# A change to a kernel

A Trainium2 kernel in raw Bass. Each change is traced through the code before it is run; then its result is given, and at the end why.

## The kernel

This version passes the check below. Parts that the changes do not touch are left out, as marked.

~~~python
from contextlib import ExitStack
import concourse.bass as bass
from concourse import mybir
F32 = mybir.dt.float32
F32R = mybir.dt.float32r
BF16 = mybir.dt.bfloat16
I32 = mybir.dt.int32
ALU = mybir.AluOpType
ACT = mybir.ActivationFunctionType
AX = mybir.AxisListType
P = 128
B, S, D = 2, 256, 512
T = B * S
NT = T // P
NC = D // P
SKV = 512
NH, DH = 32, 128
NP = NH // 2
# ... lines 19 to 21 left out
NE, RK, NR = 8, 16, 15
RA = P + NR + 1
EPS_LN, EPS_RMS = 1e-5, 1e-6
ROUND = 12582912.0
MID = 128.0
QMIN, QMAX = 0.0, 255.0
U1 = 2 * NH
def decoder_layer(nc, x, ctx_t, wk, wq, wv, wo, bk, bq, bv, bo, gk, gq, qscal, ra_w, base_b, router_b, bm_w,
                  expert_map, out):
    st = ExitStack()
    with st:
        def sem(name):
            return st.enter_context(nc.semaphore(name))
# ... lines 35 to 46 left out
        def here(name, shape, dt, at=None):
            return place(name, shape, dt, at)[0]
# ... lines 49 to 68 left out
        ident = here("ident", [P, P], F32)
        ident_b = here("ident_b", [P, P], BF16)
# ... lines 71 to 76 left out
        mhalf = here("mhalf", [P, NT], F32)
# ... lines 78 to 84 left out
        stats = here("stats", [P, NT, 6], F32)
        mv = here("mv", [P, NT, 2], F32)
        vare = here("vare", [P, NT], F32)
        rstd = here("rstd", [P, NT], F32)
        sc = here("sc", [P, 8], F32)
# ... lines 90 to 97 left out
        KS = T * 4
        x_res = here("x_res", [P, NT, D], F32, k_at)
        ctx_f = here("ctx_f", [P, B * NC, SKV], F32, k_at + 4 * KS)
        ctx_q = here("ctx_q", [P, B * NC, SKV], BF16, k_at + 12 * KS)
        ra_f = here("ra_f", [P, NC * RA], F32, k_at + 16 * KS)
        bm_f = here("bm_f", [P, D], F32, k_at + 18 * KS)
        bo_b = here("bo_b", [P, D], F32, k_at + 19 * KS)
        bb_b = here("bb_b", [P, D], F32, k_at + 20 * KS)
        rb_b = here("rb_b", [P, NR], F32, k_at + 21 * KS)
        em_i = here("em_i", [P, NR], I32, k_at + 21 * KS + 64)
        qs_b = here("qs_b", [P, 4], F32, k_at + 21 * KS + 128)
        xn = here("xn", [P, NT, D], F32, q_at)
        q1 = here("q1", [P, NT, D], BF16, q_at + 4 * KS)
        q1t = here("q1t", [P, NT, NC, P], BF16, q_at + 6 * KS)
        corr = here("corr", [P, B, SKV], F32, q_at + 8 * KS)
        hw = here("hw", [P, NT, P], F32, q_at + 10 * KS)
        ones_b = here("ones_b", [P, P], BF16, q_at + 11 * KS)
        small_at = q_at + 12 * KS
        emf = here("emf", [P, NR], F32, small_at)
        onehot = here("onehot", [P, NE, NR], F32, small_at + 128)
        logit = here("logit", [P, NT, NR], F32, small_at + 1024)
        pr = here("pr", [P, NT, NR], F32, small_at + 1536)
        top8 = here("top8", [P, NT, 8], F32, small_at + 2048)
        cut = here("cut", [P, NT, NR], F32, small_at + 2304)
# ... lines 122 to 128 stand in the diff
        ra_lo = here("ra_lo", [P, NC * RA], F32R, vl_at)
        bm_hi = here("bm_hi", [P, D], F32R, kh_at)
        bm_lo = here("bm_lo", [P, D], F32R, kl_at)
        hwt_hi = here("hwt_hi", [P, NT, P], F32R, qh_at)
        hwt_lo = here("hwt_lo", [P, NT, P], F32R, ql_at)
        acc = [bank(f"acc{t}", [P, D]) for t in range(NT)]
# ... lines 135 to 139 left out
        p_flat = [p_v[:].rearrange("p a b -> p (a b)"), p_s[:].rearrange("p a b -> p (a b)"),
# ... lines 141 to 151 left out
        w_hi_done = sem("w_hi_done")
        w_lo_dve = sem("w_lo_dve")
# ... lines 154 to 176 left out
        o_hi_done = sem("o_hi_done")
        o_lo_done = sem("o_lo_done")
        v_ready = sem("v_ready")
        v_hi_done = sem("v_hi_done")
        v_lo_done = sem("v_lo_done")
# ... lines 182 to 211 stand in the diff
        t_hwlo = sem("t_hwlo")
        t_y = sem("t_y")
        t_out = sem("t_out")
        def head(a, h):
            return a[:, bass.ds(h, 1), :].rearrange("p a t -> p (a t)")
# ... lines 217 to 224 left out
        def _(sp):
            for t in range(NT):
                sp.dma_start(xin[:, t, :], x[t]).then_inc(x_landed[t], 16)
            for r in range(4):
                sp.dma_start(raw[:, r, :], wk[r]).then_inc(w_landed[r], 16)
            for dst, src in ((bk_c, bk), (bq_c, bq), (bv_c, bv), (g_c, gk), (gq_c, gq)):
                sp.dma_start(dst[:], src).then_inc(const_landed, 16)
            def load_heads(w, i, before):
                for r in range(4):
                    sp.wait_ge(w_lo_dve, before + 4 * i + r - 3)
# ... lines 235 to 240 left out
            def load_wv(pair, c, n):
                sp.dma_start(raw[:, n, :], wv[bass.ds(2 * pair + c, 1)].rearrange("a p n -> (a p) n")
                             ).then_inc(w_landed[n], 16)
            def load_wo(h):
                sp.dma_start(raw[:, 1, :], wo[bass.ds(h, 1)].rearrange("a p n -> (a p) n")
                             ).then_inc(w_landed[1], 16)
            for n in range(4):
                sp.wait_ge(w_lo_dve, U1 - 3 + n if n < 2 else U1 + n - 1)
                load_wv(n // 2, n % 2, n % 2)
            def pair_loads(p):
                for j in range(4):
                    if isinstance(p, int) and j < 2:
                        sp.wait_ge(w_lo_dve, U1 + 3 + j)
                    else:
                        sp.wait_ge(w_lo_pool, 4 * p + j - 1)
                    if j % 2:
                        load_wo(2 * p + j // 2)
# ... lines 258 to 296 stand in the diff
                pe.wait_ge(t_lo, 1)
            hi = ra_hi[:].rearrange("p (c n) -> p c n", c=NC)
            lo = ra_lo[:].rearrange("p (c n) -> p c n", c=NC)
            tt = slice(t * P, (t + 1) * P)
            dst = acc[t][:, 0:RA]
            for c in range(NC):
                pe.matmul(dst, xnt_hi[:, c, tt], hi[:, c, :], start=(c == 0), stop=False)
                pe.matmul(dst, xnt_hi[:, c, tt], lo[:, c, :], start=False, stop=False)
                mm = pe.matmul(dst, xnt_lo[:, c, tt], hi[:, c, :], start=False, stop=(c == NC - 1))
            mm.then_inc(t_ra, 1)
        def base_out(pe, t):
# ... lines 308 to 314 stand in the diff
                for c in range(NC):
                    pe.matmul(dst, xnt_hi[:, c, tt], hi[:, c, :], start=(g == 0 and c == 0), stop=False,
                              skip_group_check=True)
                    pe.matmul(dst, xnt_hi[:, c, tt], lo[:, c, :], start=False, stop=False, skip_group_check=True)
                    pe.matmul(dst, xnt_lo[:, c, tt], hi[:, c, :], start=False, stop=False, skip_group_check=True)
        @block.tensor
        def _(pe):
            pe.wait_ge(consts_made, 1)
            for t in range(NT):
                pe.wait_ge(ln_done, t + 1)
                for c in range(NC):
                    mm = pe.transpose(acc[t][:, c * P:(c + 1) * P], xin[:, t, c * P:(c + 1) * P], ident[:])
                mm.then_inc(xt_ready, 1)
            def project(i, r, before):
# ... lines 329 to 334 left out
                for c in range(NC):
                    pe.matmul(acc[n][:], hi[:, c, :], xnt_hi[:, c, :], start=(c == 0), stop=False)
                    pe.matmul(acc[n][:], lo[:, c, :], xnt_hi[:, c, :], start=False, stop=False)
                    mm = pe.matmul(acc[n][:], hi[:, c, :], xnt_lo[:, c, :], start=False, stop=(c == NC - 1))
                mm.then_inc(proj_ready, 1)
            def sum_squares(sums, dst, n):
                pe.wait_ge(summed, n)
                for t in range(NT):
                    mm = pe.matmul(dst[:, t:t + 1], sums[:, t * P:(t + 1) * P], ones[:, 0:1],
# ... lines 344 to 362 left out
            def scores(h, b):
# ... lines 364 to 369 left out
                for a in range(2):
# ... lines 371 to 373 left out
                    mm = pe.matmul(p_s[:, a, :], q_hi[:, qa], k_lo[:, kb], start=False, stop=True)
                mm.then_inc(scores_ready, 1)
            def transpose_probs(s, b):
                pe.wait_ge(p_normed, s + 1)
                for m in range(2):
                    for a in range(2):
                        mm = pe.transpose(p_t[:, m, a * P:(a + 1) * P],
                                          probs[:, b, a, m * P:(m + 1) * P], ident[:])
                mm.then_inc(pt_ready, 1)
            def v_tile(pair, t, par, by, split):
# ... lines 384 to 390 left out
                for c in range(NC):
                    pe.matmul(p_v[:, t % 2, :], xnt_hi[:, c, tt], hi[:, c, :], start=(c == 0), stop=False)
                    pe.matmul(p_v[:, t % 2, :], xnt_hi[:, c, tt], lo[:, c, :], start=False, stop=False)
                    mm = pe.matmul(p_v[:, t % 2, :], xnt_lo[:, c, tt], hi[:, c, :], start=False,
                                   stop=(c == NC - 1))
                if t % 2:
                    mm.then_inc(v_ready, 1)
            def project_out(h, b, first, last):
                if b == 0:
                    pe.wait_ge(o_lo_done, h + 1)
                    pe.wait_ge(w_lo_pool, 2 * h + 2)
                for t in (2 * b, 2 * b + 1):
                    tt = slice(t * P, (t + 1) * P)
                    pe.matmul(acc[t][:], o_hi[:, tt], wo_hi[:], start=first, stop=False, skip_group_check=True)
# ... lines 405 to 411 stand in the diff
                pe.wait_ge(pt_lo_done, s + 1)
                for m in range(2):
                    cols = slice(hin * DH, (hin + 1) * DH)
                    vh, vl = v_hi[:, par, 2 * b + m, cols], v_lo[:, par, 2 * b + m, cols]
# ... lines 416 to 418 left out
                    mm = pe.matmul(dst, vh, pt_lo[:, m, :], start=False, stop=(m == 1))
                mm.then_inc(pv_done, 1)
            def pair(p, par, first=False, last=False):
                for j in range(4):
                    b = j % 2
                    h = 2 * p + j // 2
                    s = 2 * h + b
                    if not (last and j == 3):
                        scores(h + b, 1 - b)
                    transpose_probs(s, b)
                    if not last:
                        if first:
                            v_tile(p + 1, j, 1 - par, w_lo_dve, U1 + 4)
                        else:
# ... lines 433 to 438 stand in the diff
            v_tile(0, 0, 0, w_lo_dve, U1 + 2)
            v_tile(0, 1, 0, w_lo_dve, U1 + 2)
            scores(0, 0)
            sum_squares(acc_q, p_flat[2], U1)
            v_tile(0, 2, 0, w_lo_dve, U1 + 2)
            v_tile(0, 3, 0, w_lo_dve, U1 + 2)
            pe.wait_ge(ssq_out, 2)
            pair(0, 0, first=True)
            with pe.Fori(0, (NP - 2) // 2) as i:
# ... lines 448 to 488 stand in the diff
                pe.matmul(y, hwt_hi[:, t, :], bm_lo[:], start=False, stop=True, skip_group_check=True
                          ).then_inc(t_y, 1)
        @block.scalar
        def _(act):
            for t in range(NT):
                act.wait_ge(xt_ready, t + 1)
                act.copy(xnt_hi[:, :, t * P:(t + 1) * P], acc[t][:].rearrange("p (c n) -> p c n", c=NC)
                         ).then_inc(xt_hi, 1)
            def weights_hi(i, r, before, landed):
# ... lines 498 to 501 left out
                act.copy(w_hi[:, r % 2, 0:NC * DH], raw[:, r, :]).then_inc(w_hi_done, 1)
# ... lines 503 to 562 left out
            def pair(p, par, last=False):
                for j in range(4):
                    b = j % 2
                    h = 2 * p + j // 2
                    s = 2 * h + b
                    if b == 0 and not (isinstance(h, int) and h == 0):
                        act.wait_ge(pv_done, 2 * h)
                        act.activation(o_hi[:], p_o[:], ACT.Identity, bias=column(bv_c, h - 1)
                                       ).then_inc(o_hi_done, 1)
                    if b == 0 and not (last and j == 2):
                        act.wait_ge(scores_ready, 2 * h + 2)
                        split_k_hi(h + 1)
                        split_q_hi(h + 1)
                    act.wait_ge(pt_ready, s + 1)
                    act.copy(pt_hi[:], p_t[:]).then_inc(pt_hi_done, 1)
                    if not (last and j == 3):
                        exps(h + b, 1 - b)
                    if b == 1 and not last:
                        v_half_hi(p + 1, j // 2, 1 - par)
                    if b == 1:
                        act.wait_ge(w_landed[1], 16 * (NH // 2 + 3 + 2 * p + j // 2))
                        if not (isinstance(h, int) and h == 0):
                            act.wait_ge(wo_used, h)
# ... lines 586 to 591 stand in the diff
                pair(2 * i + 2, 0)
# ... lines 593 to 621 stand in the diff
            pool.memset(ident[:], 0.0).then_inc(made, 1)
            pool.memset(mhalf[:], -0.5).then_inc(made, 1)
            pool.memset(ones[:], 1.0).then_inc(made, 1)
            pool.memset(acc_k[:], 0.0).then_inc(made, 1)
            pool.memset(acc_q[:], 0.0).then_inc(made, 1)
            pool.wait_ge(made, 5)
# ... lines 628 to 634 left out
            pool.tensor_copy(ident_b[:], ident[:]).then_inc(consts_made, 1)
            def add_square(i, r, before, sums):
# ... lines 637 to 640 left out
                pool.tensor_tensor(sums[:], sums[:], square[:, r % 2, :], ALU.add).then_inc(summed, 1)
# ... lines 642 to 647 left out
            pool.tensor_tensor(rk_t[:], ssq[:], mhalf[:], ALU.pow).then_inc(rms_pow, 1)
# ... lines 649 to 653 left out
            def chunk_lo(dst, hi, slot, n):
                pool.wait_ge(w_hi_done, U1 + n + 1)
                pool.tensor_tensor(dst, raw[:, slot, :], hi, ALU.subtract).then_inc(w_lo_pool, 1)
# ... lines 657 to 659 left out
            def split_kq_lo(h):
                pool.wait_ge(kq_hi, 2 * h + 1)
                pool.tensor_tensor(k_lo[:], head(k_all, h), k_hi[:], ALU.subtract).then_inc(kq_lo, 1)
                pool.wait_ge(kq_hi, 2 * h + 2)
                pool.tensor_tensor(q_lo[:], head(q_all, h), q_hi[:], ALU.subtract).then_inc(kq_lo, 1)
            pool.wait_ge(ssq_out, 2)
            pool.tensor_tensor(rq_t[:], ssq[:], mhalf[:], ALU.pow).then_inc(rms_pow, 1)
            def pair(p, par, last=False):
                for j in range(4):
                    h = 2 * p + j // 2
                    if j % 2 == 0 and not (last and j == 2):
                        split_kq_lo(h + 1)
                    if j % 2:
# ... lines 673 to 692 stand in the diff
            def link(ins):
                nonlocal links
                links += 1
                ins.then_inc(chain, 1)
                dve.wait_ge(chain, links)
            def variance(src, t, ready):
                link(dve.bn_stats(stats[:, t, :], src))
                link(dve.bn_aggr(mv[:, t, :], stats[:, t, :]))
                dve.tensor_scalar(vare[:, t:t + 1], mv[:, t, 1:2], EPS_LN, None, ALU.add).then_inc(ready, 1)
            for t in range(NT):
                dve.wait_ge(x_landed[t], 16)
                variance(xin[:, t, :], t, ln_var)
                if t >= 1:
                    dve.wait_ge(gpow, t)
                    dve.tensor_scalar(xin[:, t - 1, :], xin[:, t - 1, :], mv[:, t - 1, 0:1], rstd[:, t - 1:t],
                                      ALU.subtract, ALU.mult).then_inc(ln_done, 1)
            dve.wait_ge(gpow, NT)
            dve.tensor_scalar(xin[:, NT - 1, :], xin[:, NT - 1, :], mv[:, NT - 1, 0:1], rstd[:, NT - 1:NT],
                              ALU.subtract, ALU.mult).then_inc(ln_done, 1)
            for t in range(NT):
                dve.wait_ge(xt_hi, t + 1)
                tt = slice(t * P, (t + 1) * P)
                dve.tensor_tensor(xnt_lo[:, :, tt], acc[t][:].rearrange("p (c n) -> p c n", c=NC),
                                  xnt_hi[:, :, tt], ALU.subtract).then_inc(xt_lo, 1)
# ... lines 717 to 760 left out
            def slot_norm(h, b):
                s = 2 * h + b
                dve.wait_ge(exp_done, 2 * s + 2)
                dve.reciprocal(rinv[:, b, :], rsum[:, b, :]).then_inc(rinv_done, 1)
# ... lines 765 to 768 left out
            def v_half_lo(pair, e, par):
                dve.wait_ge(v_hi_done, 2 * pair + e + 1)
                dve.tensor_tensor(v_lo[:, par, 2 * e:2 * e + 2, :], p_v[:], v_hi[:, par, 2 * e:2 * e + 2, :],
                                  ALU.subtract).then_inc(v_lo_done, 1)
            def out_lo(h):
                dve.wait_ge(o_hi_done, h + 1)
                dve.scalar_tensor_tensor(out=o_lo[:], in0=p_o[:], scalar=column(bv_c, h), in1=o_hi[:],
                                         op0=ALU.add, op1=ALU.subtract).then_inc(o_lo_done, 1)
# ... lines 777 to 782 left out
            dve.tensor_tensor(k_lo[:], k_all[:, 0, :], k_hi[:], ALU.subtract).then_inc(kq_lo, 1)
            dve.tensor_tensor(q_lo[:], q_all[:, 0, :], q_hi[:], ALU.subtract).then_inc(kq_lo, 1)
# ... lines 785 to 787 left out
            v_half_lo(0, 0, 0)
            mean_squares(p_flat[2], 2)
            first_pairs_lo(3)
            dve.wait_ge(rms_pow, 2)
# ... lines 792 to 798 stand in the diff
                    s = 2 * h + b
                    end = last and j == 3
                    if not end:
# ... lines 802 to 915 stand in the diff
    import numpy as np
    from concourse import bacc
    from concourse.bass_utils import run_bass_kernel_spmd
    a = {k: np.asarray(v) for k, v in inputs.items()}
    def per_head(w):
        return np.ascontiguousarray(w.reshape(NC, P, NH, DH).transpose(2, 1, 0, 3)).reshape(NH, P, NC * DH)
# ... lines 922 to 958 left out
~~~

## The check

Each version is built for the chip and then run in the instruction-level simulator with its race detector on. The run must end, and the outputs must be finite and agree with the reference within bounds. A version can fail by a data race, a semaphore race, a deadlock, NaN or inf, wrong values, a read of memory that it has not written, or a refusal by the build. The simulator fills memory that was never written with NaN and refuses most reads of bytes that still belong to an earlier tile.

## Change 1, to the kernel above

~~~diff
--- before.py
+++ after.py
@@ -122,7 +122,10 @@
         kept = here("kept", [P, NT, NR], F32, small_at + 2560)
         spread = here("spread", [P, NT, NE, NR], F32, small_at + 3072)
         gate = here("gate", [P, NT, NE], F32, small_at + 5120)
-        fsm = here("fsm", [P, NT, 4], F32, small_at + 5376)
+        fsm = here("fsm", [P, 3 * NT], F32, small_at + 5376)
+        cs = here("cs", [P, NT], F32, small_at + 5888)
+        cm = here("cm", [P, NT], F32, small_at + 5952)
+        cb = here("cb", [P, NT], F32, small_at + 6016)
         rsd = here("rsd", [P, NT], F32, small_at + 5632)
         qc = here("qc", [P, 8], F32, small_at + 5760)
         ra_hi = here("ra_hi", [P, NC * RA], F32R, vh_at)
@@ -182,30 +185,36 @@
         wo_used = sem("wo_used")
         tail_landed = [sem(f"tail_landed{n}") for n in range(8)]
         stored = sem("stored")
+        quarter = sem("quarter")
         chain = sem("chain")
-        t_xres = sem("t_xres")
+        xb_done = sem("xb_done")
+        t_acc = sem("t_acc")
+        t_ones = sem("t_ones")
         t_ctxq = sem("t_ctxq")
-        t_ones = sem("t_ones")
         t_col = sem("t_col")
         t_corr = sem("t_corr")
-        t_x1 = sem("t_x1")
         t_var = sem("t_var")
         t_pow = sem("t_pow")
+        t_coef = sem("t_coef")
         t_lin = sem("t_lin")
-        t_xn = sem("t_xn")
         t_q1 = sem("t_q1")
         t_q1t = sem("t_q1t")
         t_q1t_out = sem("t_q1t_out")
+        t_rsd = sem("t_rsd")
         t_qq = sem("t_qq")
+        t_tmp = sem("t_tmp")
         t_x2 = sem("t_x2")
+        t_xn = sem("t_xn")
+        t_xbb = sem("t_xbb")
         t_hi = sem("t_hi")
         t_lo = sem("t_lo")
         t_x3t = sem("t_x3t")
         t_x3hi = sem("t_x3hi")
         t_x3lo = sem("t_x3lo")
         t_ra = sem("t_ra")
-        t_nmax = sem("t_nmax")
+        t_sub = sem("t_sub")
         t_exp = sem("t_exp")
+        t_onehot = sem("t_onehot")
         t_hw = sem("t_hw")
         t_hwt = sem("t_hwt")
         t_hwhi = sem("t_hwhi")
@@ -258,39 +267,65 @@
                     else:
                         load_wv(p + 2, j // 2, 0)
             pair_loads(0)
-            with sp.Fori(1, 12) as p:
+            with sp.Fori(1, 11) as p:
                 pair_loads(p)
             sp.wait_ge(scores_ready, 2 * 22)
             sp.dma_start(qs_b[:], qscal.partition_broadcast(P)).then_inc(tail_landed[0], 16)
-            sp.dma_start(ctx_f[:], ctx_t).then_inc(tail_landed[1], 16)
+            half_ctx = B * NC // 2
+            sp.dma_start(ctx_f[:, 0:half_ctx, :], ctx_t[:, 0:half_ctx, :]).then_inc(tail_landed[1], 16)
+            pair_loads(11)
+            sp.dma_start(ctx_f[:, half_ctx:, :], ctx_t[:, half_ctx:, :]).then_inc(tail_landed[1], 16)
+            pair_loads(12)
             sp.dma_start(ra_f[:], ra_w).then_inc(tail_landed[2], 16)
             sp.dma_start(bo_b[:], bo.partition_broadcast(P)).then_inc(tail_landed[3], 16)
             for t in range(NT):
                 sp.dma_start(x_res[:, t, :], x[t]).then_inc(tail_landed[3], 16)
+            pair_loads(13)
             sp.dma_start(bm_f[:], bm_w).then_inc(tail_landed[4], 16)
             sp.dma_start(bb_b[:], base_b.partition_broadcast(P)).then_inc(tail_landed[5], 16)
             sp.dma_start(rb_b[:], router_b.partition_broadcast(P)).then_inc(tail_landed[6], 16)
             sp.dma_start(em_i[:], expert_map.partition_broadcast(P)).then_inc(tail_landed[7], 16)
-            with sp.Fori(12, NP) as p:
-                pair_loads(p)
+            pair_loads(14)
+            pair_loads(15)
             for t in range(NT):
                 sp.wait_ge(t_out, t + 1)
                 sp.dma_start(out[t], xn[:, t, :]).then_inc(stored, 16)
             sp.wait_ge(stored, 16 * NT)
+        def column_sums(pe, b):
+            pe.wait_ge(t_ctxq, 2 * (b + 1))
+            if b == 0:
+                pe.wait_ge(t_ones, 1)
+            else:
+                pe.wait_ge(t_corr, 1)
+            for c in range(NC):
+                mm = pe.matmul(p_flat[0], ones_b[:], ctx_q[:, b * NC + c, :], start=(c == 0), stop=(c == NC - 1))
+            mm.then_inc(t_col, 1)
+        def start_product(pe, t):
+            if t >= 2:
+                pe.wait_ge(t_tmp, t - 1)
+            pe.matmul(p_flat[t % 2], ident[:], corr[:, t // 2, :], start=True, stop=False)
+        def transpose_q1(pe, t):
+            pe.wait_ge(t_q1, t + 1)
+            if t >= 2:
+                pe.wait_ge(t_tmp, t - 1)
+            for c in range(NC):
+                mm = pe.transpose(p_flat[2 + t % 2].bitcast(BF16)[:, c * P:(c + 1) * P],
+                                  q1[:, t, c * P:(c + 1) * P], ident_b[:])
+            mm.then_inc(t_q1t, 1)
         def quant_product(pe, t):
-            b = t // 2
             pe.wait_ge(t_q1t_out, t + 1)
-            pe.wait_ge(t_x1, t + 1)
-            if t == 0:
-                pe.wait_ge(t_corr, 2)
             for c in range(NC):
-                pe.matmul(acc[t][:], q1t[:, t, c, :], ctx_q[:, b * NC + c, :], start=(c == 0), stop=(c == NC - 1))
-            if t >= 2:
-                pe.wait_ge(t_x2, t - 1)
+                pe.matmul(p_flat[t % 2], q1t[:, t, c, :], ctx_q[:, t // 2 * NC + c, :], start=False,
+                          stop=(c == NC - 1))
             for c in range(NC):
-                mm = pe.matmul(p_flat[t % 2][:, 0:1], q1t[:, t, c, :], ones_b[:, 0:1],
+                mm = pe.matmul(p_flat[2 + t % 2][:, 511:512], q1t[:, t, c, :], ones_b[:, 0:1],
                                start=(c == 0), stop=(c == NC - 1))
             mm.then_inc(t_qq, 1)
+        def transpose_x3(pe, t):
+            pe.wait_ge(t_xn, t + 1)
+            for c in range(NC):
+                mm = pe.transpose(acc[t][:, c * P:(c + 1) * P], xn[:, t, c * P:(c + 1) * P], ident[:])
+            mm.then_inc(t_x3t, 1)
         def low_rank(pe, t):
             pe.wait_ge(t_x3lo, t + 1)
             if t == 0:
@@ -308,7 +343,7 @@
             tt = slice(t * P, (t + 1) * P)
             if t == 0:
                 pe.wait_ge(w_lo_pool, NS)
-                pe.wait_ge(t_x2, NT)
+                pe.wait_ge(t_tmp, NT)
             for g in range(2):
                 hi, lo = pair_parts(g)
                 dst = p_flat[t][:, g * PW:(g + 1) * PW]
@@ -405,7 +440,9 @@
                     pe.matmul(acc[t][:], o_lo[:, tt], wo_hi[:], start=False, stop=False, skip_group_check=True)
                     mm = pe.matmul(acc[t][:], o_hi[:, tt], wo_lo[:], start=False, stop=last,
                                    skip_group_check=True)
-                if b == 1:
+                    if last:
+                        mm.then_inc(t_acc, 1)
+                if b == 1 and not last:
                     mm.then_inc(wo_used, 1)
             def probs_v(h, hin, b, par):
                 s = 2 * h + b
@@ -433,6 +470,12 @@
                             v_tile(p + 1, j, 1 - par, w_lo_pool, 4 * p - 1)
                     if not (first and j < 2):
                         project_out(h - 1, b, first=(first and j >= 2), last=False)
+                    if last:
+                        pe.wait_ge(xb_done, j + 1)
+                        pe.matmul(acc[j][:], ident[:], x_res[:, j, :], start=False, stop=False,
+                                  skip_group_check=True)
+                        if j == 3:
+                            column_sums(pe, 0)
                     if j == 0:
                         pe.wait_ge(v_lo_done, 2 * p + 2)
                     probs_v(h, j // 2, b, par)
@@ -448,41 +491,41 @@
                 pair(2 * i + 1, 1)
                 pair(2 * i + 2, 0)
             pair(NP - 1, 1, last=True)
+            column_sums(pe, 1)
             project_out(NH - 1, 0, False, True)
             project_out(NH - 1, 1, False, True)
-            pe.wait_ge(t_ones, 1)
-            for b in range(B):
-                pe.wait_ge(t_ctxq, 2 * (b + 1))
-                for c in range(NC):
-                    mm = pe.matmul(p_flat[b], ones_b[:], ctx_q[:, b * NC + c, :], start=(c == 0), stop=(c == NC - 1))
-                mm.then_inc(t_col, 1)
-            for t in range(NT):
-                pe.wait_ge(t_q1, t + 1)
-                if t >= 2:
-                    pe.wait_ge(t_q1t_out, t - 1)
-                for c in range(NC):
-                    mm = pe.transpose(p_flat[2 + t % 2].bitcast(BF16)[:, c * P:(c + 1) * P],
-                                      q1[:, t, c * P:(c + 1) * P], ident_b[:])
-                mm.then_inc(t_q1t, 1)
-                if t >= 1:
-                    quant_product(pe, t - 1)
-            quant_product(pe, NT - 1)
-            for t in range(NT):
-                pe.wait_ge(t_xn, NT + t + 1)
-                for c in range(NC):
-                    mm = pe.transpose(acc[t][:, c * P:(c + 1) * P], xn[:, t, c * P:(c + 1) * P], ident[:])
-                mm.then_inc(t_x3t, 1)
-                if t >= 1:
-                    low_rank(pe, t - 1)
-            low_rank(pe, NT - 1)
-            for t in range(NT):
-                base_out(pe, t)
-            for t in range(NT):
-                pe.wait_ge(t_hw, t + 1)
-                pe.transpose(acc[t][:, 0:P], hw[:, t, :], ident[:]).then_inc(t_hwt, 1)
+            pe.wait_ge(t_corr, 2)
+            start_product(pe, 0)
+            start_product(pe, 1)
+            transpose_q1(pe, 0)
+            transpose_q1(pe, 1)
+            quant_product(pe, 0)
+            quant_product(pe, 1)
+            transpose_q1(pe, 2)
+            start_product(pe, 2)
+            transpose_q1(pe, 3)
+            start_product(pe, 3)
+            quant_product(pe, 2)
+            quant_product(pe, 3)
+            transpose_x3(pe, 0)
+            transpose_x3(pe, 1)
+            low_rank(pe, 0)
+            base_out(pe, 0)
+            transpose_x3(pe, 2)
+            low_rank(pe, 1)
+            base_out(pe, 1)
+            transpose_x3(pe, 3)
+            low_rank(pe, 2)
+            low_rank(pe, 3)
+            base_out(pe, 2)
+            base_out(pe, 3)
+            pe.wait_ge(t_hw, 1)
+            for t in range(NT):
+                mm = pe.transpose(acc[0][:, t * P:(t + 1) * P], hw[:, t, :], ident[:])
+            mm.then_inc(t_hwt, 1)
             pe.wait_ge(t_lo, 2)
-            for t in range(NT):
-                pe.wait_ge(t_hwlo, t + 1)
+            pe.wait_ge(t_hwlo, 1)
+            for t in range(NT):
                 y = p_flat[t]
                 pe.matmul(y, hwt_hi[:, t, :], bm_hi[:], start=False, stop=False, skip_group_check=True)
                 pe.matmul(y, hwt_lo[:, t, :], bm_hi[:], start=False, stop=False, skip_group_check=True)
@@ -586,6 +629,9 @@
                         act.copy(wo_hi[:], raw[:, 1, :]).then_inc(w_hi_done, 1)
                     else:
                         pair_weights_hi(0, par, j // 2, 3 + 2 * p + j // 2)
+                    if last and j == 1:
+                        act.wait_ge(tail_landed[2], 16)
+                        act.copy(ra_hi[:], ra_f[:]).then_inc(t_hi, 1)
             pair(0, 0)
             with act.Fori(0, (NP - 2) // 2) as i:
                 pair(2 * i + 1, 1)
@@ -593,29 +639,61 @@
             pair(NP - 1, 1, last=True)
             act.wait_ge(pv_done, NS)
             act.activation(o_hi[:], p_o[:], ACT.Identity, bias=bv_c[:, NH - 1:NH]).then_inc(o_hi_done, 1)
-            act.wait_ge(tail_landed[2], 16)
-            act.copy(ra_hi[:], ra_f[:]).then_inc(t_hi, 1)
-            act.wait_ge(tail_landed[4], 16)
-            act.copy(bm_hi[:], bm_f[:]).then_inc(t_hi, 1)
-            for t in range(NT):
-                act.wait_ge(t_xn, t + 1)
-                act.activation(xn[:, t, :], xn[:, t, :], ACT.Identity, bias=qs_b[:, 1:2], scale=qc[:, 0:1]
+            def column_part(b):
+                act.wait_ge(t_col, b + 1)
+                act.activation(corr[:, b, :], p_flat[0], ACT.Identity, scale=qc[:, 3:4], bias=qc[:, 6:7]
+                               ).then_inc(t_corr, 1)
+            def linear(t):
+                act.wait_ge(t_coef, t // 2 + 1)
+                act.activation(xn[:, t, :], acc[t][:], ACT.Identity, scale=cs[:, t:t + 1], bias=cb[:, t:t + 1]
                                ).then_inc(t_lin, 1)
-            for t in range(NT):
+            def q1_out(t):
                 act.wait_ge(t_q1t, t + 1)
                 act.copy(q1t[:, t, :, :].rearrange("p c n -> p (c n)"), p_flat[2 + t % 2].bitcast(BF16)[:, 0:D]
                          ).then_inc(t_q1t_out, 1)
-            for t in range(NT):
+            def scaled(t):
+                act.wait_ge(t_qq, t + 1)
+                act.activation(rsd[:, t:t + 1], p_flat[2 + t % 2][:, 511:512], ACT.Copy, scale=qc[:, 5:6]
+                               ).then_inc(t_rsd, 1)
+                act.wait_ge(t_rsd, t + 1)
+                act.activation(xn[:, t, :], p_flat[t % 2], ACT.Identity, scale=qc[:, 2:3], bias=rsd[:, t:t + 1]
+                               ).then_inc(t_tmp, 1)
+            def normalise(t):
+                act.wait_ge(t_coef, 3 + t)
+                act.activation(xn[:, t, :], x_res[:, t, :], ACT.Identity, scale=rstd[:, t:t + 1],
+                               bias=cb[:, t:t + 1]).then_inc(t_xn, 1)
+            def x3_hi(t):
                 act.wait_ge(t_x3t, t + 1)
                 act.copy(xnt_hi[:, :, t * P:(t + 1) * P], acc[t][:].rearrange("p (c n) -> p c n", c=NC)
                          ).then_inc(t_x3hi, 1)
-            for t in range(NT):
-                act.wait_ge(t_nmax, t + 1)
-                act.activation(pr[:, t, :], logit[:, t, :], ACT.Exp, bias=fsm[:, t, 0:1], accum_out=fsm[:, t, 1:2]
-                               ).then_inc(t_exp, 1)
-            for t in range(NT):
-                act.wait_ge(t_hwt, t + 1)
-                act.copy(hwt_hi[:, t, :], acc[t][:, 0:P]).then_inc(t_hwhi, 1)
+            column_part(0)
+            column_part(1)
+            act.wait_ge(tail_landed[4], 16)
+            act.copy(bm_hi[:], bm_f[:]).then_inc(t_hi, 1)
+            for t in (0, 1):
+                linear(t)
+            for t in (0, 1):
+                q1_out(t)
+            for t in (2, 3):
+                linear(t)
+            for t in (0, 1):
+                scaled(t)
+            for t in (2, 3):
+                q1_out(t)
+            scaled(2)
+            normalise(0)
+            scaled(3)
+            normalise(1)
+            x3_hi(0)
+            normalise(2)
+            x3_hi(1)
+            normalise(3)
+            x3_hi(2)
+            x3_hi(3)
+            act.wait_ge(t_sub, 1)
+            act.activation(pr[:], logit[:], ACT.Exp).then_inc(t_exp, 1)
+            act.wait_ge(t_hwt, 1)
+            act.copy(hwt_hi[:].rearrange("p t n -> p (t n)"), acc[0][:]).then_inc(t_hwhi, 1)
         @block.gpsimd
         def _(pool):
             made = sem("made")
@@ -673,20 +751,37 @@
                         chunk_lo(wo_lo[:], wo_hi[:], 1, 4 + 4 * p + j)
                     else:
                         pair_chunk_lo(par, j // 2, 0, 4 + 4 * p + j)
+                    if last:
+                        if j == 0:
+                            pool.memset(ones_b[:], 1.0).then_inc(t_ones, 1)
+                            pool.wait_ge(tail_landed[3], 16 * (NT + 1))
+                        pool.tensor_tensor(x_res[:, j, :], x_res[:, j, :], bo_b[:], ALU.add).then_inc(xb_done, 1)
             pair(0, 0)
             with pool.Fori(0, (NP - 2) // 2) as i:
                 pair(2 * i + 1, 1)
                 pair(2 * i + 2, 0)
             pair(NP - 1, 1, last=True)
-            pool.memset(ones_b[:], 1.0).then_inc(t_ones, 1)
             pool.wait_ge(t_hi, 1)
             pool.tensor_tensor(ra_lo[:], ra_f[:], ra_hi[:], ALU.subtract).then_inc(t_lo, 1)
+            for g in range(2):
+                pool.wait_ge(t_var, g + 1)
+                pool.tensor_tensor(rstd[:, 2 * g:2 * g + 2], vare[:, 2 * g:2 * g + 2], mhalf[:, 0:2], ALU.pow
+                                   ).then_inc(t_pow, 1)
             pool.wait_ge(t_hi, 2)
             pool.tensor_tensor(bm_lo[:], bm_f[:], bm_hi[:], ALU.subtract).then_inc(t_lo, 1)
-            for t in range(2 * NT):
-                pool.wait_ge(t_var, t + 1)
-                pool.tensor_tensor(rstd[:, t % NT:t % NT + 1], vare[:, t % NT:t % NT + 1],
-                                   mhalf[:, 0:1], ALU.pow).then_inc(t_pow, 1)
+            pool.wait_ge(tail_landed[7], 16)
+            pool.tensor_copy(emf[:], em_i[:]).then_inc(made, 1)
+            pool.wait_ge(made, 6)
+            for e in range(NE):
+                ins = pool.tensor_scalar(onehot[:, e, :], emf[:], float(e), None, ALU.is_equal)
+            ins.then_inc(t_onehot, 1)
+            for t in range(NT):
+                pool.wait_ge(t_var, 3 + t)
+                pool.tensor_tensor(rstd[:, t:t + 1], vare[:, t:t + 1], mhalf[:, 0:1], ALU.pow).then_inc(t_pow, 1)
+            pool.wait_ge(tail_landed[5], 16)
+            for t in range(NT):
+                pool.wait_ge(t_xn, t + 1)
+                pool.tensor_tensor(x_res[:, t, :], x_res[:, t, :], bb_b[:], ALU.add).then_inc(t_xbb, 1)
         @block.vector
         def _(dve):
             links = 0
@@ -792,7 +887,7 @@
             slot_max(0, 0)
             v_half_lo(0, 1, 0)
             slot_norm(0, 0)
-            def pair(p, par, last=False, extra=None):
+            def pair(p, par, last=False):
                 for j in range(4):
                     b = j % 2
                     h = 2 * p + j // 2
@@ -802,114 +897,167 @@
                         slot_max(h + b, 1 - b)
                     if b == 0 and not (isinstance(h, int) and h == 0):
                         out_lo(h - 1)
+                    if last:
+                        quantise_ctx(j, 0)
                     dve.wait_ge(pt_hi_done, s + 1)
                     dve.tensor_tensor(pt_lo[:], p_t[:], pt_hi[:], ALU.subtract).then_inc(pt_lo_done, 1)
+                    if last:
+                        quantise_ctx(j, 1)
                     if not end:
                         slot_norm(h + b, 1 - b)
                     if b == 1 and not last:
                         v_half_lo(p + 1, j // 2, 1 - par)
-                    if extra:
-                        extra(j)
-            def quantise_ctx(j):
+                    if last:
+                        quantise_ctx(j, 2)
+            def quantise_ctx(j, step):
                 a = slice(2 * j, 2 * j + 2)
                 c = ctx_f[:, a, :]
-                link(dve.tensor_scalar(c, c, qc[:, 1:2], qs_b[:, 3:4], ALU.mult, ALU.add))
-                link(dve.tensor_scalar(c, c, QMIN, QMAX, ALU.max, ALU.min))
-                dve.tensor_scalar(ctx_q[:, a, :], c, ROUND, ROUND + MID, ALU.add, ALU.subtract).then_inc(t_ctxq, 1)
+                if step == 0:
+                    dve.tensor_scalar(c, c, qc[:, 1:2], qs_b[:, 3:4], ALU.mult, ALU.add).then_inc(quarter, 1)
+                elif step == 1:
+                    dve.wait_ge(quarter, 2 * j + 1)
+                    dve.tensor_scalar(c, c, QMIN, QMAX, ALU.max, ALU.min).then_inc(quarter, 1)
+                else:
+                    dve.wait_ge(quarter, 2 * j + 2)
+                    dve.tensor_scalar(ctx_q[:, a, :], c, ROUND, ROUND + MID, ALU.add, ALU.subtract
+                                      ).then_inc(t_ctxq, 1)
             pair(0, 0)
             with dve.Fori(0, (NP - 2) // 2) as i:
                 pair(2 * i + 1, 1)
                 pair(2 * i + 2, 0)
             dve.wait_ge(tail_landed[0], 16)
-            link(dve.reciprocal(qc[:, 0:1], qs_b[:, 0:1]))
-            link(dve.reciprocal(qc[:, 1:2], qs_b[:, 2:3]))
-            link(dve.tensor_tensor(qc[:, 2:3], qs_b[:, 0:1], qs_b[:, 2:3], ALU.mult))
-            link(dve.tensor_scalar(qc[:, 3:4], qs_b[:, 1:2], -1.0, MID, ALU.mult, ALU.add))
+            dve.reciprocal(qc[:, 0:1], qs_b[:, 0:1])
+            dve.reciprocal(qc[:, 1:2], qs_b[:, 2:3])
+            dve.tensor_tensor(qc[:, 2:3], qs_b[:, 0:1], qs_b[:, 2:3], ALU.mult)
+            dve.tensor_scalar(qc[:, 3:4], qs_b[:, 1:2], -1.0, MID, ALU.mult, ALU.add)
             link(dve.tensor_scalar(qc[:, 4:5], qs_b[:, 3:4], -1.0, MID, ALU.mult, ALU.add))
-            link(dve.tensor_scalar(qc[:, 5:7], qc[:, 3:5], qc[:, 2:3], None, ALU.mult))
-            dve.wait_ge(tail_landed[1], 16)
-            pair(NP - 1, 1, last=True, extra=quantise_ctx)
+            dve.tensor_tensor(qc[:, 5:6], qc[:, 4:5], qc[:, 2:3], ALU.mult)
+            link(dve.scalar_tensor_tensor(out=qc[:, 6:7], in0=qc[:, 4:5], scalar=float(D), in1=qc[:, 3:4],
+                                          op0=ALU.mult, op1=ALU.mult))
+            dve.wait_ge(tail_landed[1], 32)
+            pair(NP - 1, 1, last=True)
             out_lo(NH - 1)
-            dve.wait_ge(tail_landed[3], 16 * (NT + 1))
-            for t in range(NT):
-                link(dve.tensor_tensor(x_res[:, t, :], x_res[:, t, :], bo_b[:], ALU.add))
-            link(dve.tensor_scalar(sc[:, 0:1], qc[:, 4:5], float(D), None, ALU.mult))
-            for b in range(B):
-                dve.wait_ge(t_col, b + 1)
-                dve.tensor_scalar(corr[:, b, :], p_flat[b], sc[:, 0:1], qc[:, 5:6], ALU.add, ALU.mult
-                                  ).then_inc(t_corr, 1)
-            dve.wait_ge(wo_used, NH)
-            def normalise(t, n):
-                dve.wait_ge(t_pow, n)
-                dve.tensor_scalar(xn[:, t, :], x_res[:, t, :], mv[:, t, 0:1], rstd[:, t:t + 1],
-                                  ALU.subtract, ALU.mult).then_inc(t_xn, 1)
-            def quantise(t):
-                dve.wait_ge(t_lin, t + 1)
-                link(dve.tensor_scalar(xn[:, t, :], xn[:, t, :], QMIN, QMAX, ALU.max, ALU.min))
-                dve.tensor_scalar(q1[:, t, :], xn[:, t, :], ROUND, ROUND + MID, ALU.add, ALU.subtract
+            def later(ins):
+                nonlocal links
+                links += 1
+                ins.then_inc(chain, 1)
+                return links
+            def done(n):
+                dve.wait_ge(chain, n)
+            def pair_variance(g):
+                t0 = 2 * g
+                for t in (t0, t0 + 1):
+                    dve.wait_ge(t_acc, t + 1)
+                    n = later(dve.bn_stats(stats[:, t, :], acc[t][:]))
+                done(n - 1)
+                later(dve.bn_aggr(mv[:, t0, :], stats[:, t0, :]))
+                done(n)
+                done(later(dve.bn_aggr(mv[:, t0 + 1, :], stats[:, t0 + 1, :])))
+                dve.tensor_scalar(vare[:, t0:t0 + 2], mv[:, t0:t0 + 2, 1], EPS_LN, None, ALU.add
+                                  ).then_inc(t_var, 1)
+            def pair_coefficients(g):
+                a = slice(2 * g, 2 * g + 2)
+                dve.wait_ge(t_pow, g + 1)
+                link(dve.tensor_scalar(cs[:, a], rstd[:, a], qc[:, 0:1], None, ALU.mult))
+                link(dve.tensor_tensor(cm[:, a], mv[:, a, 0], cs[:, a], ALU.mult))
+                dve.tensor_scalar(cb[:, a], cm[:, a], -1.0, qs_b[:, 1:2], ALU.mult, ALU.add).then_inc(t_coef, 1)
+            def quantise(t0):
+                n = [0, 0]
+                for k in range(2):
+                    t = t0 + k
+                    dve.wait_ge(t_lin, t + 1)
+                    n[k] = later(dve.tensor_scalar(xn[:, t, :], xn[:, t, :], QMIN, QMAX, ALU.max, ALU.min))
+                    if k == 1:
+                        done(n[0])
+                        dve.tensor_scalar(q1[:, t0, :], xn[:, t0, :], ROUND, ROUND + MID, ALU.add, ALU.subtract
+                                          ).then_inc(t_q1, 1)
+                done(n[1])
+                dve.tensor_scalar(q1[:, t0 + 1, :], xn[:, t0 + 1, :], ROUND, ROUND + MID, ALU.add, ALU.subtract
                                   ).then_inc(t_q1, 1)
-            for t in range(NT):
-                dve.tensor_tensor(x_res[:, t, :], acc[t][:], x_res[:, t, :], ALU.add).then_inc(t_x1, 1)
-                dve.wait_ge(t_x1, t + 1)
-                variance(x_res[:, t, :], t, t_var)
-                if t >= 1:
-                    normalise(t - 1, t)
-                if t >= 2:
-                    quantise(t - 2)
-            normalise(NT - 1, NT)
-            quantise(NT - 2)
-            quantise(NT - 1)
-            for t in range(NT):
-                b = t // 2
-                dve.wait_ge(t_qq, t + 1)
-                link(dve.tensor_scalar(rsd[:, t:t + 1], p_flat[t % 2][:, 0:1], qc[:, 6:7], None, ALU.mult))
-                link(dve.scalar_tensor_tensor(out=xn[:, t, :], in0=acc[t][:],
-                                              scalar=qc[:, 2:3], in1=corr[:, b, :], op0=ALU.mult, op1=ALU.add))
-                dve.scalar_tensor_tensor(out=x_res[:, t, :], in0=xn[:, t, :], scalar=rsd[:, t:t + 1],
-                                         in1=x_res[:, t, :], op0=ALU.add, op1=ALU.add).then_inc(t_x2, 1)
+            def second_sum(t):
+                dve.wait_ge(t_tmp, t + 1)
+                dve.tensor_tensor(x_res[:, t, :], acc[t][:], xn[:, t, :], ALU.add).then_inc(t_x2, 1)
+            def stats3(t):
                 dve.wait_ge(t_x2, t + 1)
-                variance(x_res[:, t, :], t, t_var)
-                if t >= 1:
-                    normalise(t - 1, NT + t)
-            normalise(NT - 1, 2 * NT)
-            dve.wait_ge(tail_landed[5], 16)
-            dve.wait_ge(tail_landed[6], 16)
-            dve.wait_ge(tail_landed[7], 16)
-            link(dve.tensor_copy(emf[:], em_i[:]))
-            for e in range(NE):
-                link(dve.tensor_scalar(onehot[:, e, :], emf[:], float(e), None, ALU.is_equal))
-            for t in range(NT):
+                return later(dve.bn_stats(stats[:, t, :], x_res[:, t, :]))
+            def variance3(t, n):
+                done(n)
+                link(dve.bn_aggr(mv[:, t, :], stats[:, t, :]))
+                dve.tensor_scalar(vare[:, t:t + 1], mv[:, t, 1:2], EPS_LN, None, ALU.add).then_inc(t_var, 1)
+            def bias3(t):
+                dve.wait_ge(t_pow, 3 + t)
+                dve.scalar_tensor_tensor(out=cb[:, t:t + 1], in0=mv[:, t, 0:1], scalar=-1.0,
+                                         in1=rstd[:, t:t + 1], op0=ALU.mult, op1=ALU.mult).then_inc(t_coef, 1)
+            def x3_lo(t):
                 dve.wait_ge(t_x3hi, t + 1)
                 tt = slice(t * P, (t + 1) * P)
                 dve.tensor_tensor(xnt_lo[:, :, tt], acc[t][:].rearrange("p (c n) -> p c n", c=NC),
                                   xnt_hi[:, :, tt], ALU.subtract).then_inc(t_x3lo, 1)
-            for t in range(NT):
-                link(dve.tensor_tensor(x_res[:, t, :], x_res[:, t, :], bb_b[:], ALU.add))
+            pair_variance(0)
+            pair_variance(1)
+            pair_coefficients(0)
+            quantise(0)
+            pair_coefficients(1)
+            quantise(2)
+            second_sum(0)
+            n = stats3(0)
+            second_sum(1)
+            variance3(0, n)
+            n = stats3(1)
+            second_sum(2)
+            bias3(0)
+            variance3(1, n)
+            n = stats3(2)
+            second_sum(3)
+            bias3(1)
+            variance3(2, n)
+            n = stats3(3)
+            x3_lo(0)
+            bias3(2)
+            variance3(3, n)
+            x3_lo(1)
+            bias3(3)
+            x3_lo(2)
+            x3_lo(3)
+            dve.wait_ge(tail_landed[6], 16)
             for t in range(NT):
                 dve.wait_ge(t_ra, t + 1)
-                link(dve.tensor_tensor(logit[:, t, :], acc[t][:, P:P + NR], rb_b[:], ALU.add))
-                dve.tensor_reduce(fsm[:, t, 0:1], logit[:, t, :], AX.X, ALU.max, negate=True).then_inc(t_nmax, 1)
-            for t in range(NT):
-                dve.wait_ge(t_exp, t + 1)
-                link(dve.reciprocal(fsm[:, t, 2:3], fsm[:, t, 1:2]))
-                link(dve.tensor_scalar(pr[:, t, :], pr[:, t, :], fsm[:, t, 2:3], None, ALU.mult))
-                link(dve.max(out=top8[:, t, :], in_=pr[:, t, :]))
-                link(dve.match_replace(out=cut[:, t, :], in_to_replace=top8[:, t, :], in_values=pr[:, t, :],
-                                       imm_value=-1.0))
-                link(dve.scalar_tensor_tensor(out=kept[:, t, :], in0=cut[:, t, :], scalar=0.0, in1=pr[:, t, :],
-                                              op0=ALU.is_lt, op1=ALU.mult))
-                link(dve.tensor_tensor(spread[:, t, :, :], kept[:, t, :].unsqueeze(1).to_broadcast([P, NE, NR]),
-                                       onehot[:], ALU.mult))
-                link(dve.tensor_reduce(gate[:, t, :], spread[:, t, :, :], AX.X, ALU.add))
-                dve.scalar_tensor_tensor(out=hw[:, t, :].rearrange("p (e r) -> p e r", e=NE),
-                                         in0=acc[t][:, 0:P].rearrange("p (e r) -> p e r", e=NE), scalar=2.0,
-                                         in1=gate[:, t, :].unsqueeze(2).to_broadcast([P, NE, RK]),
-                                         op0=ALU.mult, op1=ALU.mult).then_inc(t_hw, 1)
-            for t in range(NT):
-                dve.wait_ge(t_hwhi, t + 1)
-                dve.tensor_tensor(hwt_lo[:, t, :], acc[t][:, 0:P], hwt_hi[:, t, :], ALU.subtract
-                                  ).then_inc(t_hwlo, 1)
-            for t in range(NT):
+                n = later(dve.tensor_tensor(logit[:, t, :], acc[t][:, P:P + NR], rb_b[:], ALU.add))
+            done(n)
+            def wide(a):
+                return a.unsqueeze(2).to_broadcast([P, NT, NR])
+            link(dve.tensor_reduce(fsm[:, 0:NT], logit[:], AX.X, ALU.max))
+            dve.tensor_tensor(logit[:], logit[:], wide(fsm[:, 0:NT]), ALU.subtract).then_inc(t_sub, 1)
+            dve.wait_ge(t_exp, 1)
+            link(dve.tensor_reduce(fsm[:, NT:2 * NT], pr[:], AX.X, ALU.add))
+            link(dve.reciprocal(fsm[:, 2 * NT:3 * NT], fsm[:, NT:2 * NT]))
+            link(dve.tensor_tensor(pr[:], pr[:], wide(fsm[:, 2 * NT:3 * NT]), ALU.mult))
+            for t in range(NT):
+                n = later(dve.max(out=top8[:, t, :], in_=pr[:, t, :]))
+            done(n)
+            for t in range(NT):
+                n = later(dve.match_replace(out=cut[:, t, :], in_to_replace=top8[:, t, :], in_values=pr[:, t, :],
+                                            imm_value=-1.0))
+            done(n)
+            link(dve.scalar_tensor_tensor(out=kept[:], in0=cut[:], scalar=0.0, in1=pr[:],
+                                          op0=ALU.is_lt, op1=ALU.mult))
+            dve.wait_ge(t_onehot, 1)
+            for t in range(NT):
+                n = later(dve.tensor_tensor(spread[:, t, :, :], kept[:, t, :].unsqueeze(1).to_broadcast([P, NE, NR]),
+                                            onehot[:], ALU.mult))
+            done(n)
+            link(dve.tensor_reduce(gate[:], spread[:], AX.X, ALU.add))
+            for t in range(NT):
+                ins = dve.scalar_tensor_tensor(out=hw[:, t, :].rearrange("p (e r) -> p e r", e=NE),
+                                               in0=acc[t][:, 0:P].rearrange("p (e r) -> p e r", e=NE), scalar=2.0,
+                                               in1=gate[:, t, :].unsqueeze(2).to_broadcast([P, NE, RK]),
+                                               op0=ALU.mult, op1=ALU.mult)
+            ins.then_inc(t_hw, 1)
+            dve.wait_ge(t_hwhi, 1)
+            dve.tensor_tensor(hwt_lo[:].rearrange("p t n -> p (t n)"), acc[0][:],
+                              hwt_hi[:].rearrange("p t n -> p (t n)"), ALU.subtract).then_inc(t_hwlo, 1)
+            for t in range(NT):
+                dve.wait_ge(t_xbb, t + 1)
                 dve.wait_ge(t_y, t + 1)
                 dve.tensor_tensor(xn[:, t, :], p_flat[t], x_res[:, t, :], ALU.add).then_inc(t_out, 1)
 def kernel(**inputs):
~~~

### Trace

1. The hunks in order.
 - Tiles: `fsm` becomes [P, 12]; `cs`, `cm`, `cb` are new at small_at + 5888, 5952 and 6016.
 - Semaphores: `quarter`, `xb_done`, `t_acc`, `t_coef`, `t_rsd`, `t_tmp`, `t_xbb`, `t_sub`, `t_onehot` are new; `t_xres`, `t_x1`, `t_nmax` go.
 - SP queue: `sp.Fori(1, 12)` becomes `sp.Fori(1, 11)`; `Fori(12, NP)` becomes plain calls `pair_loads(11)` to `pair_loads(15)` among the tail loads; `ctx_f` is loaded in halves. This touches `raw` slots 0 and 1, `w_landed`, `tail_landed`.
 - PE: `column_sums`, `start_product`, the x_res matmul into `acc[j]`, a new tail order over `p_flat` and `acc`.
 - ACT: `ra_hi` is copied inside the last pair; tail work becomes `linear`, `scaled`, `normalise`.
 - Pool: `ones_b` and the bias add move into the last pair; `emf` and `onehot` move here.
 - DVE: `quantise_ctx` is split in three steps; the tail is batched over tokens.

2. Small tiles. `fsm` takes 48 bytes from 5376, ending at 5424, below `rsd` at 5632. `qc` ends at 5792, below `cs` at 5888; `cs`, `cm`, `cb` are 16 bytes each and end at 5904, 5968 and 6032. Nothing printed overlaps. With KS = 512 * 4 = 2048, small_at is q_at + 12 KS, so 6032 bytes stay in heads 12 to 14, which are dead once head 21 is scored.

3. SP hunk: which wait does an unrolled `pair_loads(p)` issue? The body reads `if isinstance(p, int) and j < 2: sp.wait_ge(w_lo_dve, U1 + 3 + j)`, otherwise `sp.wait_ge(w_lo_pool, 4 * p + j - 1)`. Inside `sp.Fori` the loop value is not a Python int, as the start of the passing code needs: its call `pair_loads(0)` alone is meant to take the first branch. In the new code p = 11, 12, 13, 14, 15 are literals and are ints.

4. Values with U1 = 64.
 - p = 0: j = 0 waits `w_lo_dve` 67, j = 1 waits 68. Correct for the first chunks.
 - p = 10 (in the loop): waits `w_lo_pool` 39, 40, 41, 42.
 - p = 11, before: `w_lo_pool` 43, 44, 45, 46. After: `w_lo_dve` 67, `w_lo_dve` 68, then `w_lo_pool` 45, 46.
 - p = 15, after: `w_lo_dve` 67, 68, then `w_lo_pool` 61, 62.
 The DVE counts belong to the opening phase: PE itself uses `w_lo_dve, U1 + 4` only for the first pair. They were met long before p = 11, and holding back this phase's refills is the job of `w_lo_pool`. So j = 0 and j = 1 of five calls have no effective wait on the slot's readers.

5. What is in the slots then? For p = 10, j = 2 runs `load_wv(12, 1, 0)` into `raw[:, 0, :]`, after Pool count 41. Pool reads that slot in pair 10, j = 2: `pair_chunk_lo(par, j // 2, 0, 4 + 4 * p + j)`, the chunk whose completion raises `w_lo_pool` to 43; ACT reads it first in `pair_weights_hi(0, ...)`. The call `pair_loads(11)` with j = 0 then runs `load_wv(13, 0, 0)`, again into `raw[:, 0, :]`. The removed value 43 was exactly the count saying that reader had finished.

6. Does another wait supply the order? Before p = 11, SP has `sp.wait_ge(scores_ready, 2 * 22)`. Count 44 is `scores(21, 1)`, which PE issues at pair 10, j = 2, as the first item of that step. At that point nothing requires ACT or Pool to have finished chunk 43: the Pool subtract of pair 10, j = 2 follows `w_hi_done`, and no PE event that SP waits for hangs on it. SP's last Pool wait was 42, from p = 10, j = 3. So the order covers up to chunk 42, one short.
 For p = 11, j = 1, `load_wo(22)` writes `raw[:, 1, :]`, where the wo chunk loaded at p = 10, j = 3 still awaits Pool count 44. Only 42 is known.

7. Does the queue order close it? The new DMA follows the `qs_b` and `ctx_f` half loads on the same queue. The Trainium skill's DMA page says completion is not FIFO per issuing engine and that two DMAs through one engine are not ordered without the completion semaphore. Queue position therefore orders neither one load of `raw` against another nor a load against ACT and Pool reads.
 For p = 12 there is not even a scores wait: after `pair_loads(11)`, j = 2 loads slot 0 past count 45 and j = 3 loads slot 1 past 46; then one `ctx_f` half is issued and `pair_loads(12)`, j = 0 writes slot 0 at once. The earlier slot 0 load may still be in flight, and its readers (count 47) have not been waited for. Both a write over a write and a write over reads are unordered. Calls 13, 14 and 15 repeat it.

8. Consequence on `w_landed`. Two loads of slot 0 can be outstanding on `w_landed[0]`, so a wait for the lower multiple of 16 can be met by mixed increments, the hazard the DMA page names for one semaphore shared by two in-flight DMAs. That accompanies the same missing wait; the overlap on `raw` against ACT and Pool is already unordered at p = 11.

9. Remaining places. `ra_hi` in the last pair takes 4 * 144 * 4 = 2304 bytes at vh_at, within the par 0 half of `v_hi` if that tile sits at vh_at as the name suggests; pair 15 reads par 1, and ACT has passed `pv_done` 60 by then, so pair 14's reads are over. `ones_b` at head 11 is dead by pair 15, and `column_sums(pe, 0)` waits `t_ones`. `column_sums(pe, 1)` reuses `p_flat[0]` only after `t_corr` 1. The x_res matmul waits `xb_done` j + 1, and Pool's add waits `tail_landed[3]` 80, the sum of bo and four x loads; ACT's `wo_used` 30 comes from `project_out(29, 1)`, issued before PE waits `xb_done` 2, so no cycle appears. `load_wv(16..17)` reaches chunks 32 to 35 as the old loop did; the size of `wv` is left out.

10. Weighing. The slot overwrite follows from printed lines on every schedule as an absence of ordering, and it comes in the middle of the head loop, before any new tail code. A semaphore race on `w_landed` and wrong weights are side effects of the same loss. The forecast is an unordered DMA write into `raw` against ACT's or Pool's read, reported as a data race.

Verdict before the run: it fails with a data race (chance of passing: 4 in 100).

### Result

The version failed with a data race.

~~~text
RaceCondition: Single-core race (core 0)
WRITE(raw_65) without proper synchronization with prior op READ(raw_65) which is Activation instruction #464, but this WRITE is only synchronized with Activation instructions through #457. The current op is SDMA packets on HWDGE queue of SP (qSPDynamicHW) engines 0,1,2,3,4,5,6,7,8,9,10,11,12,13,14,15 (#123 on engine 0).
Prior Instruction I-2204 : ACT TensorCopy wait:S[w_landed0]>=R[Activation_tmp_2201] out=[dt.float32r@w_hi_67_set+512:[[2048, 128], [1, 512]]] in=[dt.float32@raw_65_set:[[2048, 128], [1, 512]]]  update:S[w_hi_done]++1
Current Instruction I-310 :  SP DMACopy wait:S[w_lo_dve]>=67 out=[dt.float32@raw_65_set:[[2048, 128], [1, 512]]] in=[dt.float32@in_wv_set+1703936:[[512, 128], [1, 512]]] queue=qSPDynamicHW mode=Copy oob_is_err=True cce_op=AluOpType.bypass single_packet=False ant_dge_precooked=True  update:S[w_landed0]+=16
~~~

## Trying a fix

Steps 3 to 6 found this. I-310 is `load_wv(13, 0, 0)`: its wait is `w_lo_dve` 67, and 1703936 is 26 × 65536. Its write meets ACT's slot 0 read, I-2204 (#464). Only literal 0 may take that branch; others need `w_lo_pool`.

~~~diff
--- before.py
+++ after.py
@@ -259,5 +259,5 @@
             def pair_loads(p):
                 for j in range(4):
-                    if isinstance(p, int) and j < 2:
+                    if isinstance(p, int) and p == 0 and j < 2:
                         sp.wait_ge(w_lo_dve, U1 + 3 + j)
                     else:
~~~

Literal calls 11 to 15 again wait `w_lo_pool` 4p + j - 1, so 43 and 44 precede the first two refills at p = 11; call 0 keeps 67 and 68. The waits match the old loop's, and no tail load that an earlier pair needs stands behind them, so a new deadlock is unlikely. The rewritten tail has never run: its `made` count of 6 rests partly on left-out lines, and a second fault may show there. Chance of passing: 77 in 100.

The patched version passed the check.

The run confirms the cause, and the patch cures it, though the patched version was not run on a chip: the unrolled calls 11 to 15 wait on `w_lo_pool` again, as 1 to 10 do in the loop. Nothing of the change is given up; the unrolled calls and the `ctx_f` halves stay. The printed code shows no other place to mend. The `made` doubt rested on left-out lines and no fault showed; no hunk of the tail was tested alone.

## Why change 1 failed

Engines and DMA queues run independently and meet only through semaphores, so a refill of `raw` must wait for a count that is reached only after the slot's reads are done; a count met in the opening phase orders nothing later. The rule comes from the message and the Trainium skill's overview page. Before the change, `sp.Fori` kept 11 to 15 off the int branch. With change 1 unpatched, a chip could copy overwritten weights; that was not run.

The trace in hindsight. Steps 3 to 6 decided it, and they hold. Step 3 inferred that the `sp.Fori` value is not an int; the result bears that out. The later overlaps of step 7 and the `w_landed` side effect of step 8 were not reported; the patched version restores the waits they lacked. Step 9 rested on a tile name for `vh_at` and left the size of `wv` open; the message settles neither, though the patched version's pass speaks against a checker fault there.

To carry over. When iterations of a hardware loop are unrolled into calls with Python constants, check each `isinstance(p, int)` test in the body, and recompute which semaphore and count each new call waits for.
